# A change to a kernel

A Trainium2 kernel in raw Bass. Each change is traced through the code before it is run; then its result is given, and at the end why.

## The inputs

From the reference program:

~~~python
kernel_name = 'mk_flamingo_gated_d2_seqx_r2_8e8914'
~~~

The reference program's inputs, by name, type and shape:

~~~text
x: float32 [2, 2048, 512]
ctx_1024: float32 [2, 154, 512]
mask_Bx1xSxS2_ik1: int32 [2, 1, 2048, 154]
g_xattn: float32 [2]
g_ffn: float32 [2]
L0_xattn_wq: float32 [512, 512]
L0_xattn_wk: float32 [512, 512]
L0_xattn_wv: float32 [512, 512]
L0_xattn_wo: float32 [512, 512]
L0_xattn_bq: float32 [512]
L0_xattn_bk: float32 [512]
L0_xattn_bv: float32 [512]
L0_xattn_bo: float32 [512]
L0_ffn_gate_w: float32 [512, 64]
L0_ffn_shared_gate_w: float32 [512, 1]
L0_ffn_shared_gate_up_w: float32 [512, 2048]
L0_ffn_shared_down_w: float32 [1024, 512]
L0_ffn_expert_gate_up_w: float32 [64, 512, 512]
L0_ffn_expert_down_w: float32 [64, 256, 512]
L1_xattn_wq: float32 [512, 512]
L1_xattn_wk: float32 [512, 512]
L1_xattn_wv: float32 [512, 512]
L1_ffn_W_Q: float32 [512, 512]
L1_ffn_W_K: float32 [512, 512]
L1_ffn_W_O: float32 [512, 512]
L1_ffn_W_inv: float32 [512, 512]
L1_ffn_V_fwd: float32 [8, 512, 64]
L1_ffn_W_fwd: float32 [8, 512, 64]
L1_ffn_U_fwd: float32 [8, 512, 64]
L1_ffn_b_fwd: float32 [8, 512]
L1_ffn_V_inv: float32 [8, 512, 64]
L1_ffn_W_inv_exp: float32 [8, 512, 64]
L1_ffn_U_inv: float32 [8, 512, 64]
L1_ffn_b_inv: float32 [8, 512]
L1_ffn_router_w1: float32 [512, 512]
L1_ffn_router_b1: float32 [512]
L1_ffn_router_w2: float32 [8, 512]
L1_ffn_router_b2: float32 [8]
L1_ffn_alpha_bi: float32 []
L1_ffn_expert_bias: float32 [8]
~~~

## The kernel

This version passes the check below. Parts that the changes do not touch are left out, as marked.

~~~python
from contextlib import ExitStack
import concourse.bass as bass
from concourse import mybir
F32, F16, BF16 = mybir.dt.float32, mybir.dt.float16, mybir.dt.bfloat16
U32 = mybir.dt.uint32
ALU, ACT = mybir.AluOpType, mybir.ActivationFunctionType
AX = mybir.AxisListType
P = 128
D = 512
KT = D // P
BATCH, SEQ, CTX = 2, 2048, 154
T = BATCH * SEQ
BLK = 512
TPB = BLK // P
NBB = SEQ // BLK
HEADS, HD = 16, 32
HH = HEADS // 2
REM = CTX - P
HG = P // HD
E, TOPK, CAP = 64, 8, 256
SLOTS = E * CAP
EI = 256
IS = 1024
FB = IS // P
RH, KE, RR = 512, 8, 64
KR = KE * RR
WS = 256.0
EPS = 1e-5
BIG = 65536.0
EPL = 16
class Engine:
    def __init__(self, eng, sem):
        self.eng, self.sem, self.n = eng, sem, 0
    def mark(self, ins):
        ins.then_inc(self.sem, 1)
        self.n += 1
        return (self.sem, self.n)
    def need(self, *tokens):
        for sem, value in tokens:
            self.eng.wait_ge(sem, value)
class Port:
    def __init__(self, sem):
        self.sem, self.n = sem, 0
    def mark(self, ins):
        ins.then_inc(self.sem, 16)
        self.n += 16
        return (self.sem, self.n)
class SoftPort:
    def __init__(self, sem, per_turn):
        self.sem, self.per_turn, self.n, self.base = sem, per_turn, 0, 0
    def turn(self, g):
        self.base = g * self.per_turn
    def mark(self, ins):
        ins.then_inc(self.sem, 16)
        self.n += 16
        return (self.sem, self.base + self.n)
class Ring:
    def __init__(self, bufs):
        self.bufs = bufs
        self.reset()
    def reset(self):
        self.free, self.was, self.at = [()] * len(self.bufs), [()] * len(self.bufs), 0
    def take(self):
        i = self.at % len(self.bufs)
        self.at += 1
        free = self.free[i]
        assert free is not None, "taken before its last user gave it back"
        self.was[i], self.free[i] = free, None
        return self.bufs[i], i, free
    def give(self, i, *tokens):
        self.free[i] = tokens
class Core:
    def __init__(self, nc, ctx):
        self.nc, self.ctx = nc, ctx
        self.sems, self.ports, self.soft = [], [], []
        self.engines = []
        for name, engine in (("tensor", nc.tensor), ("scalar", nc.scalar), ("vector", nc.vector),
                             ("gpsimd", nc.gpsimd), ("sync", nc.sync)):
            sem = ctx.enter_context(nc.semaphore(f"s_{name}"))
            self.engines.append(Engine(engine, sem))
            self.sems.append(sem)
        self.pe, self.act, self.vec, self.pool, self.sp = self.engines
        self.idle = ctx.enter_context(nc.sbuf_tensor("idle", [P, 2], F32))
        nc.gpsimd.memset(self.idle[:, :], 0.0)
    def port(self, name):
        sem = self.ctx.enter_context(self.nc.semaphore(name))
        self.sems.append(sem)
        self.ports.append(Port(sem))
        return self.ports[-1]
    def soft_port(self, name, per_turn):
        self.soft.append(SoftPort(self.ctx.enter_context(self.nc.semaphore(name)), per_turn))
        return self.soft[-1]
    def meet(self):
        for p in self.ports:
            if p.n:
                self.sp.need((p.sem, p.n))
        for p in self.soft:
            if p.n:
                assert p.n == p.per_turn
                self.pool.need((p.sem, p.base + p.n))
        if any(p.n for p in self.soft):
            self.nc.gpsimd.tensor_tensor(self.idle[:, 0:1], self.idle[:, 1:2], self.idle[:, 1:2], ALU.add)
        self.nc.all_engine_barrier()
        for sem in self.sems:
            self.nc.sync.sem_clear(sem)
        self.nc.all_engine_barrier()
        for e in self.engines:
            e.n = 0
        for p in self.ports + self.soft:
            p.n = 0
def split3(c, out, lhs, rhs, ks, start=True, stop=True):
    n = len(ks)
    for i, k in enumerate(ks):
        for j, (a, b) in enumerate(((0, 0), (0, 1), (1, 0))):
            mm = c.nc.tensor.matmul(out, lhs(a, k), rhs(b, k), start=start and i == 0 and j == 0,
                                    stop=stop and i == n - 1 and j == 2)
    return mm
def load_split(c, stage, port, dst, src, after=()):
    c.sp.need(*after)
    got = port.mark(c.nc.sync.dma_start(stage, src))
    c.act.need(got)
    hi = c.act.mark(c.nc.scalar.activation(dst(0), stage, ACT.Copy, scale=WS))
    c.vec.need(hi, got)
    return (c.vec.mark(c.nc.vector.scalar_tensor_tensor(dst(1), stage, WS, dst(0), ALU.mult, ALU.subtract)),)
class NormBuffers:
    def __init__(self, c, ctx, tag, banks, turned=2, nx=3):
        nc = c.nc
        sb = lambda n, s, d: ctx.enter_context(nc.sbuf_tensor(f"{tag}_{n}", s, d))
# ... lines 129 to 138 left out
    def reset(self):
        for r in (self.x, self.z, self.zs, self.zT):
            r.reset()
def load_tokens(c, nb, src, row):
    x, i, free = nb.x.take()
    c.sp.need(*free)
    got = nb.px[i].mark(c.nc.sync.dma_start(
        x[:, :, :], src[bass.ds(row, BLK), :].rearrange("(t p) d -> p t d", p=P)))
    return x, i, got
def statistics(c, K, nb, w):
    nc, x = c.nc, w["x"]
# ... lines 150 to 155 left out
    c.act.need(tok)
    sd = c.act.mark(nc.scalar.activation(nb.sd[:, :], nb.mv[:, :, 1], ACT.Sqrt, bias=K.eps[:, 0:1]))
    c.vec.need(sd)
    w["rstd"] = c.vec.mark(nc.vector.reciprocal(nb.rstd[:, :], nb.sd[:, :]))
    w["zT"], w["zi"], w["zT_free"] = nb.zT.take()
    w["turned"] = []
def halves(c, nb, w, t, low):
    nc = c.nc
    z, i, free = nb.z.take()
    c.vec.need(w["rstd"], *free)
    w["x_done"] = c.vec.mark(nc.vector.tensor_scalar(z[:, :], w["x"][:, t, :], nb.mv[:, t, 0:1],
                                                     nb.rstd[:, t:t + 1], ALU.subtract, ALU.mult))
    zs, j, free = nb.zs.take()
    c.act.need(w["x_done"], *free)
    hi = c.act.mark(nc.scalar.copy(zs[:, 0, :], z[:, :]))
    low.need(hi)
    lo = low.mark(low.eng.tensor_tensor(zs[:, 1, :], z[:, :], zs[:, 0, :], ALU.subtract))
    nb.z.give(i, lo)
    w["zs", t] = (zs, j, lo)
# ... lines 175 to 177 left out
    bank, bi, free = nb.banks.take()
# ... lines 179 to 191 left out
def place(h):
    return (h % HG) * (HH // HG) + h // HG
class Consts:
    pass
def constants(c, ctx, I):
    nc, K = c.nc, Consts()
    sb = lambda n, s, d: ctx.enter_context(nc.sbuf_tensor(n, s, d))
    K.id32, K.id16, K.eps = sb("id32", [P, P], F32), sb("id16", [P, P], F16), sb("eps", [P, 1], F32)
    K.gates, K.tg, K.tgw = sb("gates", [P, 4], F32), sb("tg", [P, 4], F32), sb("tgw", [P, 4], F32)
    pg = c.port("gates_in")
    tok = c.pool.mark(nc.gpsimd.memset(K.id32[:, :], 0.0))
    c.pool.need(tok)
    tok = c.pool.mark(nc.gpsimd.affine_select(out=K.id32[:, :], in_=K.id32[:, :], compare_op=ALU.not_equal,
                                              fill=1.0, base=0, pattern=[[-1, P]], channel_multiplier=1))
    c.vec.need(tok)
    c.vec.mark(nc.vector.tensor_copy(K.id16[:, :], K.id32[:, :]))
    c.vec.mark(nc.vector.memset(K.eps[:, :], EPS))
    for i, g in enumerate((I["g_xattn"], I["g_ffn"])):
        got = pg.mark(nc.sync.dma_start(K.gates[:, 2 * i:2 * i + 2],
                                        g.rearrange("(a n) -> a n", a=1).broadcast_to([P, 2])))
        c.sp.need(got)
    c.act.need(got)
    tok = c.act.mark(nc.scalar.activation(K.tg[:, :], K.gates[:, :], ACT.Tanh))
    c.vec.need(tok)
    c.vec.mark(nc.vector.tensor_scalar(K.tgw[:, :], K.tg[:, :], 1.0 / WS, None, ALU.mult))
    c.meet()
    return K
def attention(c, K, I, layer, src, dst, R=None, oute=None):
    nc = c.nc
    L0 = layer == 0
    with ExitStack() as ctx:
        sb = lambda n, s, d: ctx.enter_context(nc.sbuf_tensor(f"at{layer}_{n}", s, d))
        port = lambda n: c.port(f"at{layer}_{n}")
        gen = Ring([ctx.enter_context(nc.psum_tensor(f"at{layer}_g{i}", [P, 512], F32)) for i in range(2)])
        trp = Ring([ctx.enter_context(nc.psum_tensor(f"at{layer}_t{i}", [P, 512], F32)) for i in range(2)])
        S = ctx.enter_context(nc.psum_tensor(f"at{layer}_S", [P, HH, 256], F32))
        nrm = NormBuffers(c, ctx, f"at{layer}", gen, turned=1, nx=4 if L0 else 3)
        wq = sb("wq", [P, 2, KT, D], F16)
        wk, wv = sb("wk", [P, KT, D], F32), sb("wv", [P, KT, D], F32)
        kctx = sb("kctx", [P, KT, CTX], F32)
        rctx = sb("rctx", [P, KT, P], F32)
        KTn = sb("KT", [P, KT, CTX], F32)
        V = sb("V", [P, HEADS, P], F32)
        VR = sb("VR", [P, KT, P], F32)
        qT = Ring([sb(f"qT{i}", [P, KT, BLK], F32) for i in range(2)])
        s = Ring([sb(f"s{i}", [P, HH, CTX], F32) for i in range(3)])
        prob = Ring([sb(f"p{i}", [P, HH * (P + HD)], F32) for i in range(2)])
        pT = Ring([sb(f"pT{i}", [P, HH + 2, BLK], F32) for i in range(2)])
        mx, sm, rs = (Ring([sb(f"{n}{i}", [P, HH], F32) for i in range(3)]) for n in ("mx", "sm", "rs"))
        pw, pk, pv, pc, pr = (port(n) for n in ("wq", "wk", "wv", "kctx", "rctx"))
        pst = [port(f"st{i}") for i in range(len(nrm.x.bufs))]
# ... lines 243 to 246 left out
        pv.mark(nc.sync.dma_start(wv[:, :, :], wv_d))
        if L0:
            wo = sb("wo", [P, 2, KT, D], F16)
            oT = Ring([sb(f"oT{i}", [P, 2, KT, BLK], F16) for i in range(1)])
            bq, bqs, bk = sb("bq", [P, KT], F32), sb("bqs", [P, KT], F32), sb("bk", [P, KT], F32)
            bv, bo, tbo = sb("bv", [P, D], F32), sb("bo", [P, D], F32), sb("tbo", [P, D], F32)
            limi = [sb(f"mi{i}", [P, TPB, CTX], mybir.dt.int32) for i in range(1)]
            lim = Ring([sb(f"lim{i}", [P, TPB, CTX], F32) for i in range(2)])
            pb, pm = port("bias"), port("mask")
            stage1 = qT.bufs[1]
            load_split(c, stage1[:, :, :], port("wo"), lambda h: wo[:, h, :, :],
# ... lines 258 to 261 left out
            for dstb, n in ((bv, "bv"), (bo, "bo")):
                got = pb.mark(nc.sync.dma_start(dstb[:, :], I[f"L0_xattn_{n}"].rearrange("(a n) -> a n", a=1)
                                                .broadcast_to([P, D])))
            c.vec.need(got)
            c.vec.mark(nc.vector.tensor_scalar(bqs[:, :], bq[:, :], HD ** -0.5, None, ALU.mult))
            c.vec.mark(nc.vector.tensor_scalar(tbo[:, :], bo[:, :], K.tg[:, 0:1], None, ALU.mult))
        else:
            oF = Ring([sb(f"oF{i}", [P, KT, BLK], F32) for i in range(1)])
        c.vec.mark(nc.vector.memset(V[:, :, :], 0.0))
        c.vec.mark(nc.vector.memset(VR[:, :, :], 0.0))
        for b in prob.bufs:
            c.pool.mark(nc.gpsimd.memset(b[:, :], 0.0))
        if not L0:
            rb = ReturnBuffers(c, ctx)
        c.meet()
        with nc.Fori(0, BATCH) as g:
            for r in (gen, trp, qT, s, prob, pT, mx, sm, rs, *((oT, lim) if L0 else (oF,))):
                r.reset()
            nrm.reset()
            if not L0:
                rb.turn(g)
            gotc = pc.mark(nc.sync.dma_start(kctx[:, :, :], I["ctxT"][bass.ds(g, 1), :, :]
# ... lines 284 to 287 left out
            def load(b):
                row = g * SEQ + b * BLK
                x, xi, got = load_tokens(c, nrm, src, row)
                w = blocks[b] = dict(x=x, xi=xi, got=got, row=row, tile=g * (SEQ // P) + b * TPB)
                if L0:
                    c.sp.need(*mask_free[0])
                    w["mask"] = pm.mark(nc.sync.dma_start(limi[0][:, :, :], I["mask"][bass.ds(row, BLK), :]
                                                          .rearrange("(t p) n -> p t n", p=P)))
            mask_free = [()]
            def limits(b):
                l, li, free = lim.take()
                c.vec.need(blocks[b]["mask"], *free)
                a = c.vec.mark(nc.vector.tensor_scalar(l[:, :, :], limi[0][:, :, :], 0.0, None, ALU.not_equal))
                mask_free[0] = (a,)
                c.vec.need(a)
                a = c.vec.mark(nc.vector.tensor_scalar(l[:, :, :], l[:, :, :], 1e30, -1e30, ALU.mult, ALU.add))
                c.vec.need(a)
                a = c.vec.mark(nc.vector.tensor_scalar(l[:, :, :], l[:, :, :], 100.0, None, ALU.add))
                blocks[b]["m"] = (l, li, a)
            def gather_returns_begin(b):
                begin_returns(c, R, rb, blocks[b])
            def gather_returns(b, t):
                gather_tile(c, rb, oute, blocks[b], t)
            def add_returns(b, t):
                add_tile(c, rb, blocks[b], t)
            def stats(b):
                statistics(c, K, nrm, blocks[b])
            def turn_z(b, t):
                turn_tile(c, K, nrm, blocks[b], t)
            def prepare(b, t):
                w = blocks[b]
                halves(c, nrm, w, t, c.vec)
                w["x_ready"] = w["x_done"]
                if L0:
                    c.pool.need(w["x_done"])
                    w["x_ready"] = c.pool.mark(nc.gpsimd.tensor_tensor(w["x"][:, t, :], w["x"][:, t, :],
                                                                       tbo[:, :], ALU.add))
            def project(b, m):
                w = blocks[b]
                if m == 0:
                    w["q"], w["qi"], free = qT.take()
                    c.act.need(*free)
                    c.pe.need(*w["turned"])
                bank, bi, free = gen.take()
                c.pe.need(*free)
                mm = split3(c, bank[:, :], lambda h, k: wq[:, h, k, m * P:(m + 1) * P],
                            lambda h, k: w["zT"][:, h, k, :], range(KT))
                tok = c.pe.mark(mm)
                c.act.need(tok)
                sc = HD ** -0.5 / WS
                if L0:
                    out = c.act.mark(nc.scalar.activation(w["q"][:, m, :], bank[:, :], ACT.Identity,
                                                          bias=bqs[:, m:m + 1], scale=sc))
                else:
                    out = c.act.mark(nc.scalar.activation(w["q"][:, m, :], bank[:, :], ACT.Copy, scale=sc))
                gen.give(bi, out)
                w["q_ready"] = out
                if m == KT - 1:
                    nrm.zT.give(w["zi"], tok)
            score_free = [()]
            def scores(b, u, t):
                w = blocks[b]
                c.pe.need(w["q_ready"], *score_free[0])
                for h in range(HH):
                    o, m = HD * (h % HG), 2 * u + h // HG
                    mm = nc.tensor.matmul(S[:, place(h), 0:CTX], w["q"][o:o + HD, m, t * P:(t + 1) * P],
                                          KTn[o:o + HD, m, :], start=True, stop=True)
                tok = c.pe.mark(mm)
                if (u, t) == (1, TPB - 1):
                    qT.give(w["qi"], tok)
                sb_, si, free = s.take()
                c.vec.need(*free)
                mxb, mi, free = mx.take()
                c.vec.need(*free)
                smb, smi, free = sm.take()
                c.vec.need(*free)
                rsb, ri, free = rs.take()
                c.vec.need(*free)
                c.vec.need(tok)
                if L0:
                    l, li, lt = w["m"]
                    c.vec.need(lt)
                    a = c.vec.mark(nc.vector.scalar_tensor_tensor(
                        sb_[:, :, :], S[:, :, 0:CTX], -100.0,
                        l[:, t:t + 1, :].broadcast_to([P, HH, CTX]), ALU.max, ALU.min))
                    score_free[0] = (a,)
                    if (u, t) == (1, TPB - 1):
                        lim.give(li, a)
                    c.vec.need(a)
                    top = c.vec.mark(nc.vector.tensor_reduce(mxb[:, :], sb_[:, :, :], AX.X, ALU.max))
                    c.pool.need(top)
                    sub = c.pool.mark(nc.gpsimd.tensor_tensor(
                        sb_[:, :, :], sb_[:, :, :], mxb[:, :, None].broadcast_to([P, HH, CTX]), ALU.subtract))
                else:
                    top = c.vec.mark(nc.vector.tensor_reduce(mxb[:, :], S[:, :, 0:CTX], AX.X, ALU.max))
                    c.vec.need(top)
                    sub = c.vec.mark(nc.vector.tensor_tensor(
                        sb_[:, :, :], S[:, :, 0:CTX], mxb[:, :, None].broadcast_to([P, HH, CTX]), ALU.subtract))
                    score_free[0] = (sub,)
                mx.give(mi, sub)
                return dict(b=b, u=u, t=t, s=sb_, si=si, sm=smb, smi=smi, rs=rsb, ri=ri, sub=sub)
            def exponentials(v):
                c.act.need(v["sub"])
                v["ex"] = c.act.mark(nc.scalar.activation(v["s"][:, :, :], v["s"][:, :, :], ACT.Exp))
            def probabilities(v):
                sb_, smb, rsb = v["s"], v["sm"], v["rs"]
                pb_, v["pi"], free = prob.take()
                c.pool.need(*free)
                v["p"] = pb_
                c.vec.need(v["ex"])
                a = c.vec.mark(nc.vector.tensor_reduce(smb[:, :], sb_[:, :, :], AX.X, ALU.add))
                c.vec.need(a)
                r = c.vec.mark(nc.vector.reciprocal(rsb[:, :], smb[:, :]))
                sm.give(v["smi"], r)
                c.pool.need(r)
                main = pb_[:, 0:HH * P].rearrange("p (h n) -> p h n", h=HH)
                rem = pb_[:, HH * P:].rearrange("p (j r n) -> p r j n", r=HG, n=HD)
                srem = sb_[:, :, P:CTX].rearrange("p (r j) n -> p r j n", r=HG)
                rrem = rsb[:, :].rearrange("p (r j) -> p r j", r=HG)[:, :, :, None]
                nc.gpsimd.tensor_tensor(main, sb_[:, :, 0:P], rsb[:, :, None].broadcast_to([P, HH, P]), ALU.mult)
                tok = c.pool.mark(nc.gpsimd.tensor_tensor(rem[:, :, :, 0:REM], srem,
                                                          rrem.broadcast_to([P, HG, HH // HG, REM]), ALU.mult))
                s.give(v["si"], tok)
                rs.give(v["ri"], tok)
                v["p_ready"] = tok
            def turn(v):
                w, u, t = blocks[v["b"]], v["u"], v["t"]
                if t == 0:
                    w["pT", u] = (*pT.take(), [])
                ptb, _, pT_free, outs = w["pT", u]
                c.pe.need(v["p_ready"])
                for j0 in range(0, HH + 2, 4):
                    n = min(4, HH + 2 - j0)
                    bank, bi, free = trp.take()
                    c.pe.need(*free)
                    for j in range(n):
                        mm = nc.tensor.transpose(bank[:, j * P:(j + 1) * P],
                                                 v["p"][:, (j0 + j) * P:(j0 + j + 1) * P], K.id32[:, :])
                    tok = c.pe.mark(mm)
                    e = c.vec if j0 == 8 else c.act
                    e.need(tok, *pT_free)
                    dst_ = ptb[:, j0:j0 + n, t * P:(t + 1) * P]
                    srcb = bank[:, 0:n * P].rearrange("p (j n) -> p j n", j=n)
                    out = e.mark(nc.vector.tensor_copy(dst_, srcb) if j0 == 8 else nc.scalar.copy(dst_, srcb))
                    trp.give(bi, out)
                    outs.append(out)
                prob.give(v["pi"], tok)
            def values(b, u, gi):
                w = blocks[b]
                ptb, pti, _, ready = w["pT", u]
                c.pe.need(*ready)
                if (u, gi) == (0, 0):
                    w["o"], w["oi"], free = (oT if L0 else oF).take()
                    c.act.need(*free)
                    c.vec.need(*(oT if L0 else oF).was[w["oi"]])
                    w["o_ready"] = []
                grp = 2 * u + gi
                bank, bi, free = gen.take()
                c.pe.need(*free)
                for j in range(HG):
                    nc.tensor.matmul(bank[:, :], V[:, grp * HG + j, :],
                                     ptb[:, place(gi * HG + j), :],
                                     start=(j == 0), stop=False)
                tok = c.pe.mark(nc.tensor.matmul(bank[:, :], VR[:, grp, :], ptb[:, HH + gi, :],
                                                 start=False, stop=True))
                c.act.need(tok)
                if L0:
                    hi = c.act.mark(nc.scalar.copy(w["o"][:, 0, grp, :], bank[:, :]))
                    c.vec.need(hi)
                    out = c.vec.mark(nc.vector.tensor_tensor(w["o"][:, 1, grp, :], bank[:, :],
                                                             w["o"][:, 0, grp, :], ALU.subtract))
                else:
                    out = c.act.mark(nc.scalar.copy(w["o"][:, grp, :], bank[:, :]))
# ... lines 461 to 464 left out
            def finish(b, tiles):
# ... lines 466 to 468 left out
                for t in tiles:
                    bank, bi, free = gen.take()
                    c.pe.need(*free)
                    if L0:
                        mm = split3(c, bank[:, :], lambda h, k: w["o"][:, h, k, t * P:(t + 1) * P],
                                    lambda h, k: wo[:, h, k, :], range(KT))
# ... lines 475 to 480 left out
                    out = c.vec.mark(nc.vector.scalar_tensor_tensor(
                        x[:, t, :], bank[:, :], K.tgw[:, 0:1] if L0 else K.tg[:, 1:2], x[:, t, :],
                        ALU.mult, ALU.add))
                    gen.give(bi, out)
                if TPB - 1 not in tiles:
                    return
                (oT if L0 else oF).give(w["oi"], tok)
                c.sp.need(out)
                st = pst[xi].mark(nc.sync.dma_start(
# ... lines 490 to 494 left out
            for m in range(KT):
                bank, bi, free = gen.take()
                c.pe.need(*free)
                for k in range(KT):
                    mm = nc.tensor.matmul(bank[:, 0:CTX], wk[:, k, m * P:(m + 1) * P], kctx[:, k, :],
                                          start=(k == 0), stop=(k == KT - 1))
                tok = c.pe.mark(mm)
                c.vec.need(tok)
                if L0:
                    out = c.vec.mark(nc.vector.tensor_scalar(KTn[:, m, :], bank[:, 0:CTX], bk[:, m:m + 1],
                                                             None, ALU.add))
                else:
                    out = c.vec.mark(nc.vector.tensor_copy(KTn[:, m, :], bank[:, 0:CTX]))
                gen.give(bi, out)
            for rem in range(2):
# ... lines 510 to 516 left out
                for h in range(HG):
# ... lines 518 to 520 left out
                    i_ = bank[:, :].rearrange("p (g h n) -> p g h n", g=KT, h=HG)[rows, :, h, :]
                    if L0:
                        b_ = bv[:, :].rearrange("p (g h n) -> p g h n", g=KT, h=HG)[rows, :, h, :]
                        out = c.vec.mark(nc.vector.tensor_tensor(o, i_, b_, ALU.add))
                    else:
                        out = c.vec.mark(nc.vector.tensor_copy(o, i_))
                gen.give(bi, out)
            c.pe.need(out)
            UPB = 2 * TPB
            units = [(b, u, t) for b in range(NBB) for u in range(2) for t in range(TPB)]
            steps = len(units) + 9
            tasks = {n: [] for n in range(-1, steps)}
            def plan(n, f, *args):
                tasks[max(n, -1)].append((f, args))
            for b in range(NBB):
                n = b * UPB
                if b:
                    plan(n - (15 if L0 else 10), load, b)
                if L0:
                    plan(n - 7, limits, b)
                else:
                    plan(n - 10, gather_returns_begin, b)
                    for t in range(TPB):
                        plan(n + (-10, -9, -7, -6)[t], gather_returns, b, t)
                        plan(n + (-8, -7, -6, -5)[t], add_returns, b, t)
                early = 6 if L0 else 0
                plan(n - 5 - early, stats, b)
                for t in range(TPB):
                    plan(n - 4 + t // 2 - early, prepare, b, t)
                    plan(n - 3 + t // 2 - early, turn_z, b, t)
                for m in range(KT):
                    plan(n + ((-8, -7, -6, -5) if L0 else (-2, -2, -1, -1))[m], project, b, m)
                for u in range(2):
                    for gi in range(2):
                        plan(n + TPB * (u + 1) + 3 + gi, values, b, u, gi)
                for t in range(TPB):
                    plan(n + UPB + 5 + (min(t, 2) if L0 else 0), finish, b, [t])
            for f, args in tasks[-1]:
                f(*args)
            v = {}
            for n in range(steps):
                if n - 3 in v:
                    turn(v[n - 3])
                if n - 2 in v:
                    probabilities(v[n - 2])
                if n < len(units):
                    v[n] = scores(*units[n])
                if n - 1 in v:
                    exponentials(v[n - 1])
                for f, args in tasks[n]:
                    f(*args)
            c.meet()
class Routing:
    def __init__(self, nc, ctx):
        sb = lambda n, s, d: ctx.enter_context(nc.sbuf_tensor(n, s, d))
        self.slots = sb("slots", [P, T // P, TOPK], U32)
        self.weights = sb("weights", [P, T // P, TOPK], F32)
def shared_and_route(c, K, I, R, src, dst, zrows, ids):
    nc = c.nc
    with ExitStack() as ctx:
        sb = lambda n, s, d: ctx.enter_context(nc.sbuf_tensor(f"sh_{n}", s, d))
        port = lambda n: c.port(f"sh_{n}")
        ps = lambda n, s: ctx.enter_context(nc.psum_tensor(f"sh_{n}", s, F32))
        gen = Ring([ps(f"g{i}", [P, 512]) for i in range(3)])
        gu = Ring([ps(f"gu{i}", [P, 2, 512]) for i in range(2)])
        LG = ps("LG", [P, TPB, E + 1])
        nrm = NormBuffers(c, ctx, "sh", gen)
        wgu, wdn = sb("wgu", [P, 2, KT, 2 * IS], F16), sb("wdn", [P, 2, FB, D], F16)
        wgt = sb("wgt", [P, 2, KT, E + 1], F16)
        actT = sb("actT", [P, 2, FB, BLK], F16)
        act32 = Ring([sb(f"a{i}", [P, BLK], F32) for i in range(2)])
        silu = Ring([sb(f"si{i}", [P, BLK], F32) for i in range(2)])
        stage = nrm.x.bufs
        pw, pst, pz, psc = port("w"), [port(f"st{i}") for i in range(3)], port("z"), [c.soft_port(f"sh_sc{i}", 16 * TPB * TOPK * NBB // 2) for i in range(2)]
        pzs = [port(f"zs{i}") for i in range(2)]
        tri, ones = sb("tri", [P, P], BF16), sb("ones", [P, P], BF16)
        one32 = sb("one32", [P, P], F32)
        iexp, iexpi = sb("iexp", [P, E], F32), sb("iexpi", [P, E], mybir.dt.int32)
        tokf, toki = sb("tokf", [P, TPB], F32), sb("toki", [P, TPB], mybir.dt.int32)
        tokb = Ring([sb(f"tk{i}", [P, TPB], F32) for i in range(2)])
        count, countb, sum4 = sb("count", [P, E], F32), sb("countb", [P, E], BF16), sb("sum4", [P, E], F32)
        ex, rep = sb("ex", [P, TPB, E], F32), sb("rep", [P, TPB, E], F32)
        M = sb("M", [P, TPB, E], BF16)
        top, idx, idxf = sb("top", [P, TPB, TOPK], F32), sb("idx", [P, TPB, TOPK], U32), sb("idxf", [P, TPB, TOPK], F32)
        mx, sm, rs = sb("mx", [P, TPB], F32), sb("sm", [P, TPB], F32), sb("rs", [P, TPB], F32)
        w8, slot, far = sb("w8", [P, TPB, TOPK], F32), sb("slot", [P, TPB, E], F32), sb("far", [P, TPB, E], F32)
        eq, slotk = sb("eq", [P, TPB, TOPK, E], F32), sb("slotk", [P, TPB, TOPK], F32)
        kept = sb("kept", [P, TPB, TOPK], F32)
        slotu = Ring([sb(f"su{i}", [P, TPB, TOPK], U32) for i in range(2)])
        sg = sb("sg", [P, TPB], F32)
        wgu_d = I["L0_ffn_shared_gate_up_w"].rearrange("(k p) n -> p k n", p=P)
        wdn_d = I["L0_ffn_shared_down_w"].rearrange("(k p) n -> p k n", p=P)
        last = ()
        for n in range(4):
# ... lines 615 to 620 left out
        load_split(c, stage[0][:, :, 0:E + 1], pw, lambda h: wgt[:, h, :, :],
                   I["gates65"].rearrange("(k p) n -> p k n", p=P), after=last)
        a = c.pool.mark(nc.gpsimd.memset(one32[:, :], 1.0))
        c.pool.need(a)
        a = c.pool.mark(nc.gpsimd.affine_select(out=one32[:, :], in_=one32[:, :], compare_op=ALU.is_gt, fill=0.0,
                                                base=0, pattern=[[1, P]], channel_multiplier=-1))
        b = c.pool.mark(nc.gpsimd.iota(iexpi[:, :], pattern=[[CAP, E]], base=0, channel_multiplier=0))
        b = c.pool.mark(nc.gpsimd.iota(toki[:, :], pattern=[[P, TPB]], base=0, channel_multiplier=1))
        c.vec.need(a, b)
        c.vec.mark(nc.vector.tensor_copy(tri[:, :], one32[:, :]))
# ... lines 631 to 639 left out
        with nc.Fori(0, BATCH) as g:
# ... lines 641 to 643 left out
            for q in psc:
                q.turn(g)
            blocks, held = {}, dict(route=(), scat=(), actT=(), LG=(), pos=())
            def load(b):
                row = g * SEQ + b * BLK
                x, xi, got = load_tokens(c, nrm, src, row)
                blocks[b] = dict(x=x, xi=xi, got=got, row=row)
            def keep_rows(b, t):
                w = blocks[b]
                halves(c, nrm, w, t, c.vec)
                zs, j, lo = w["zs", t]
                c.sp.need(lo)
                w["stored", t] = pzs[j].mark(nc.sync.dma_start(
                    zrows[bass.ds(w["row"] + t * P, P), :], zs[:, :, :].rearrange("p h d -> p (h d)")))
            def turn_rows(b, t):
                turn_tile(c, K, nrm, blocks[b], t, stored=(blocks[b]["stored", t],))
            def logits(b):
                w = blocks[b]
                c.pe.need(*w["turned"], *held["LG"])
                for t in range(TPB):
                    mm = split3(c, LG[:, t, :], lambda h, k: w["zT"][:, h, k, t * P:(t + 1) * P],
                                lambda h, k: wgt[:, h, k, :], range(KT))
                w["logits"] = c.pe.mark(mm)
            def choose(b):
                w = blocks[b]
                v = nc.vector
                c.vec.need(w["logits"], *held["route"])
                a = c.vec.mark(v.tensor_reduce(mx[:, :], LG[:, :, 0:E], AX.X, ALU.max))
                c.vec.need(a)
                a = c.vec.mark(v.tensor_tensor(ex[:, :, :], LG[:, :, 0:E], mx[:, :, None].broadcast_to([P, TPB, E]),
                                               ALU.subtract))
                c.act.need(a, w["logits"])
                e1 = c.act.mark(nc.scalar.activation(ex[:, :, :], ex[:, :, :], ACT.Exp, scale=1.0 / WS))
                e2 = c.act.mark(nc.scalar.activation(sg[:, :], LG[:, :, E], ACT.Exp, scale=-1.0 / WS))
                held["LG"] = (a, e2)
                c.vec.need(e1)
                for t in range(TPB):
                    a = c.vec.mark(v.max(top[:, t, :], ex[:, t, :]))
                c.vec.need(a)
                for t in range(TPB):
                    c.vec.mark(v.max_index(idx[:, t, :], top[:, t, :], ex[:, t, :]))
                    a = c.vec.mark(v.match_replace(rep[:, t, :], top[:, t, :], ex[:, t, :], -1.0))
                b_ = c.vec.mark(v.tensor_reduce(sm[:, :], top[:, :, :], AX.X, ALU.add))
                c.vec.need(a)
                w["chosen"] = c.vec.mark(v.tensor_scalar(M[:, :, :], rep[:, :, :], 0.0, None, ALU.is_lt))
                c.vec.mark(v.tensor_scalar(idxf[:, :, :], idx[:, :, :], float(CAP), None, ALU.mult))
                c.vec.need(b_)
                a = c.vec.mark(v.reciprocal(rs[:, :], sm[:, :]))
                c.vec.need(a, e2)
                c.vec.mark(v.tensor_tensor(w8[:, :, :], top[:, :, :], rs[:, :, None].broadcast_to([P, TPB, TOPK]),
                                           ALU.mult))
                a = c.vec.mark(v.tensor_scalar(sg[:, :], sg[:, :], 1.0, None, ALU.add))
                c.vec.need(a)
                a = c.vec.mark(v.reciprocal(sg[:, :], sg[:, :]))
                c.vec.need(a)
                w["sg"] = c.vec.mark(v.tensor_scalar(sg[:, :], sg[:, :], K.tgw[:, 2:3], None, ALU.mult))
            def positions(b):
                w = blocks[b]
# ... lines 702 to 712 left out
                c.vec.need(tok)
                a = c.vec.mark(v.tensor_tensor(slot[:, :, :], pos, iexp[:, None, :].broadcast_to([P, TPB, E]), ALU.add))
                b_ = c.vec.mark(v.tensor_scalar(far[:, :, :], pos, float(CAP), BIG, ALU.is_ge, ALU.mult))
                gen.give(bi, b_)
                c.vec.need(b_)
                a = c.vec.mark(v.tensor_tensor(slot[:, :, :], slot[:, :, :], far[:, :, :], ALU.max))
                d = c.vec.mark(v.tensor_reduce(sum4[:, :], M[:, :, :].rearrange("p t e -> p e t"), AX.X, ALU.add))
                c.vec.need(d)
                d = c.vec.mark(v.tensor_tensor(count[:, :], count[:, :], sum4[:, :], ALU.add))
                c.vec.need(d)
                d = c.vec.mark(v.tensor_copy(countb[:, :], count[:, :]))
                held["pos"] = (d,)
                shape = [P, TPB, TOPK, E]
                a = c.vec.mark(v.tensor_tensor(eq[:, :, :, :], iexp[:, None, None, :].broadcast_to(shape),
                                               idxf[:, :, :, None].broadcast_to(shape), ALU.is_equal))
                c.vec.need(a)
                a = c.vec.mark(v.tensor_tensor(eq[:, :, :, :], eq[:, :, :, :],
                                               slot[:, :, None, :].broadcast_to(shape), ALU.mult))
                c.vec.need(a)
                a = c.vec.mark(v.tensor_reduce(slotk[:, :, :], eq[:, :, :, :], AX.X, ALU.add))
                c.vec.need(a)
                su, si, free = slotu.take()
                c.vec.need(*free)
                tk, ti, free = tokb.take()
# ... lines 737 to 741 left out
                c.vec.need(a)
                c.vec.mark(v.tensor_scalar(tokf[:, :], tokf[:, :], float(BLK), None, ALU.add))
                k = c.vec.mark(v.tensor_scalar(kept[:, :, :], slotk[:, :, :], BIG, K.tg[:, 2:3], ALU.is_lt, ALU.mult))
                c.vec.need(k)
                k = c.vec.mark(v.tensor_tensor(R.weights[:, tl, :], w8[:, :, :], kept[:, :, :], ALU.mult))
                held["route"] = (k, tok)
                c.pool.need(a)
                for t in range(TPB):
                    for j in range(TOPK):
                        s_ = psc[si].mark(nc.gpsimd.indirect_dma_start(
                            ids, bass.IndirectOffsetOnAxis(su[:, t, j:j + 1], 0), tk[:, t:t + 1], None,
                            bounds_check=SLOTS - 1, oob_is_err=False))
                slotu.give(si, s_)
                tokb.give(ti, s_)
            def up(b, f):
# ... lines 757 to 771 left out
                a = c.vec.mark(nc.vector.scalar_tensor_tensor(a_[:, :], bank[:, 1, :], 1.0 / WS, si_[:, :],
                                                              ALU.mult, ALU.mult))
                gu.give(bi, s_, a)
                silu.give(sii, a)
# ... lines 776 to 780 left out
            def low(b):
                a_, ai, hi, f = blocks[b]["a"]
                c.vec.need(hi)
                lo = c.vec.mark(nc.vector.tensor_tensor(actT[:, 1, f, :], a_[:, :], actT[:, 0, f, :], ALU.subtract))
                act32.give(ai, lo)
                blocks[b]["lo"] = lo
            def down(b):
# ... lines 788 to 790 left out
                for t in range(TPB):
# ... lines 792 to 797 left out
                    out = c.vec.mark(nc.vector.scalar_tensor_tensor(x[:, t, :], bank[:, :], sg[:, t:t + 1],
                                                                    x[:, t, :], ALU.mult, ALU.add))
                    gen.give(bi, out)
                held["actT"] = (tok,)
# ... lines 802 to 834 left out
def experts(c, K, I, zrows, ids, oute):
    nc = c.nc
    with ExitStack() as ctx:
        sb = lambda n, s, d: ctx.enter_context(nc.sbuf_tensor(f"ex_{n}", s, d))
        port = lambda n: c.port(f"ex_{n}")
        ps = lambda n, s: ctx.enter_context(nc.psum_tensor(f"ex_{n}", s, F32))
        NS = CAP // P
        EK = EI // P
# ... lines 843 to 852 left out
        xT = Ring([sb(f"xT{i}", [P, 2, KT, CAP], F16) for i in range(2)])
        silu, a32 = (Ring([sb(f"{n}{i}", [P, EK, CAP], F32) for i in range(2)]) for n in ("si", "a"))
        aT = Ring([sb(f"aT{i}", [P, 2, EK, CAP], F16) for i in range(2)])
        o32 = Ring([sb(f"oo{i}", [P, NS, D], F32) for i in range(2)])
# ... lines 857 to 860 left out
        bank, _, free = tr.take()
# ... lines 862 to 866 left out
        with nc.Fori(0, E // EPL) as g:
# ... lines 868 to 871 left out
            ci = c.vec.mark(nc.vector.tensor_copy(cols[:, :], idxu[:, bass.ds(g * (EPL * NS), EPL * NS)]))
            ex = {}
            def fetch(e):
                q = ex[e] = {}
                q["s1"], q["i1"], free = st1.take()
                c.sp.need(*free)
# ... lines 878 to 886 left out
                for s in range(NS):
# ... lines 888 to 890 left out
                    n = e * NS + s
                    gx = px[xi].mark(nc.gpsimd.indirect_dma_start(
                        x[:, :, :, :].rearrange("p h k n -> p (h k n)"), None, zrows,
                        bass.IndirectOffsetOnAxis(cols[:, n:n + 1], 0)))
                    q["x"].append((x, xi, gx))
            def split_weights(e):
                q = ex[e]
                q["w1"], q["j1"], free = w1.take()
                c.act.need(q["g1"], *free)
                q["w1r"] = []
                for k in range(0, KT, 2):
# ... lines 902 to 904 left out
                    q["w1r"].append(c.vec.mark(nc.vector.scalar_tensor_tensor(
                        q["w1"][:, 1, k:k + 2, :], q["s1"][:, k:k + 2, :], WS, q["w1"][:, 0, k:k + 2, :],
                        ALU.mult, ALU.subtract)))
                st1.give(q["i1"], q["w1r"][-1])
                q["w2"], q["j2"], free = w2.take()
# ... lines 910 to 912 left out
                q["w2r"] = c.vec.mark(nc.vector.scalar_tensor_tensor(
                    q["w2"][:, 1, :, :], q["s2"][:, :, :], WS, q["w2"][:, 0, :, :], ALU.mult, ALU.subtract))
                st2.give(q["i2"], q["w2r"])
            def turn_rows(e):
                q = ex[e]
                xt, q["xti"], xT_free = xT.take()
                q["xT"], q["xTr"] = xt, []
# ... lines 920 to 934 left out
            def up(e):
                q = ex[e]
                bank, bi, free = gu.take()
                c.pe.need(*q["xTr"], *q["w1r"], *free)
                for f in range(2 * EK):
                    mm = split3(c, bank[:, f // EK, (f % EK) * CAP:(f % EK + 1) * CAP],
                                lambda h, k: q["w1"][:, h, k, f * P:(f + 1) * P],
                                lambda h, k: q["xT"][:, h, k, :], range(KT))
                q["up"] = tok = c.pe.mark(mm)
                w1.give(q["j1"], tok)
                xT.give(q["xti"], tok)
                q["bank"], q["bi"] = bank, bi
            def activate(e):
                q = ex[e]
                si_, sii, free = silu.take()
                c.act.need(q["up"], *free)
                G, U = (q["bank"][:, j, :].rearrange("p (k n) -> p k n", k=EK) for j in range(2))
# ... lines 952 to 954 left out
                a = c.vec.mark(nc.vector.scalar_tensor_tensor(a_[:, :, :], U, 1.0 / WS, si_[:, :, :],
                                                              ALU.mult, ALU.mult))
                gu.give(q["bi"], s_, a)
                silu.give(sii, a)
# ... lines 959 to 962 left out
                q["aTr"] = c.vec.mark(nc.vector.tensor_tensor(at[:, 1, :, :], a_[:, :, :], at[:, 0, :, :],
                                                              ALU.subtract))
                a32.give(ai, q["aTr"])
                q["aT"], q["ati"] = at, ati
            def down(e):
                q = ex[e]
                c.pe.need(q["aTr"], q["w2r"])
                o, oi, free = o32.take()
# ... lines 971 to 1007 left out
class ReturnBuffers:
    def __init__(self, c, ctx):
        nc = c.nc
        sb = lambda n, s, d: ctx.enter_context(nc.sbuf_tensor(f"rt_{n}", s, d))
        self.rows = Ring([sb(f"g{i}", [P, TOPK, D], F32) for i in range(2)])
        self.slots, self.weights = sb("at", [P, TPB, TOPK], U32), sb("w", [P, TPB, TOPK], F32)
        self.ports = [c.soft_port(f"rt_p{i}", 16 * TOPK * TPB * NBB // 2) for i in range(2)]
        for b in self.rows.bufs:
            c.vec.mark(nc.vector.memset(b[:, :, :], 0.0))
    def turn(self, g):
        self.rows.reset()
        self.gathered, self.added = (), ()
        for q in self.ports:
            q.turn(g)
def begin_returns(c, R, rb, w):
    nc = c.nc
    c.vec.need(*rb.gathered, *rb.added)
    w["slots"] = c.vec.mark(nc.vector.tensor_copy(rb.slots[:, :, :], R.slots[:, bass.ds(w["tile"], TPB), :]))
    w["weights"] = c.vec.mark(nc.vector.tensor_copy(rb.weights[:, :, :], R.weights[:, bass.ds(w["tile"], TPB), :]))
def gather_tile(c, rb, oute, w, t):
    buf, bi, free = rb.rows.take()
    c.pool.need(w["slots"], *free)
    for k in range(TOPK):
        tok = rb.ports[bi].mark(c.nc.gpsimd.indirect_dma_start(
            buf[:, k, :], None, oute, bass.IndirectOffsetOnAxis(rb.slots[:, t, k:k + 1], 0),
            bounds_check=SLOTS - 1, oob_is_err=False))
    rb.gathered = (tok,)
    w["rows", t] = (buf, bi, tok)
def add_tile(c, rb, w, t):
    x = w["x"]
    buf, bi, tok = w["rows", t]
    c.vec.need(w["got"], w["weights"], tok)
    for k in range(TOPK):
        a = c.vec.mark(c.nc.vector.scalar_tensor_tensor(x[:, t, :], buf[:, k, :], rb.weights[:, t, k:k + 1],
                                                        x[:, t, :], ALU.mult, ALU.add))
        c.vec.need(a)
    rb.rows.give(bi, a)
    rb.added = (a,)
def fused_experts(c, K, I, src, dst):
    nc = c.nc
    PS = 1.0 / 64.0
    with ExitStack() as ctx:
        sb = lambda n, s, d: ctx.enter_context(nc.sbuf_tensor(f"fe_{n}", s, d))
        port = lambda n: c.port(f"fe_{n}")
        ps = lambda n, s: ctx.enter_context(nc.psum_tensor(f"fe_{n}", s, F32))
# ... lines 1053 to 1055 left out
        NJ = 2 * KR // P
# ... lines 1057 to 1068 left out
        sel32, sel = sb("sel32", [2 * KE, NJ, P], F32), sb("sel", [2 * KE, NJ, P], F16)
        lg, ex = sb("lg", [P, TPB, 2, KE], F32), sb("exr", [P, TPB, 2, KE], F32)
        mx, sm, rs = (sb(n, [P, TPB, 2], F32) for n in ("mx", "sm", "rs"))
        wr = sb("wr", [P, TPB, 2, KE], F32)
        wT = Ring([sb(f"wT{i}", [2 * KE, 2, BLK], F16) for i in range(2)])
# ... lines 1074 to 1085 left out
        small(r2[:, :, :], I["L1_ffn_router_w2T"].rearrange("(k p) m -> p k m", p=P))
        with nc.allow_non_contiguous_dma(reason="a bias by feature, once"):
            small(b1[:, :], I["L1_ffn_router_b1"].rearrange("(k p) -> p k", p=P))
        row = lambda n, w: I["L1_ffn_" + n].rearrange("(a n) -> a n", a=1).broadcast_to([P, w])
# ... lines 1090 to 1093 left out
        def fetch(name):
            b, i, free = xs.take()
            c.sp.need(*free)
            return b, i, pl[3 + i].mark(nc.sync.dma_start(b[:, :, :], view(name)))
# ... lines 1098 to 1140 left out
        bank, bi, free = gen.take()
# ... lines 1142 to 1172 left out
            def load(b):
                row_ = g * SEQ + b * BLK
                x, xi, got = load_tokens(c, nrm, src, row_)
                blocks[b] = dict(x=x, xi=xi, got=got, row=row_)
# ... lines 1177 to 1191 left out
            def halve(b):
                w = blocks[b]
                c.act.need(w["scan"], *held["czs"])
                for k in range(KT):
                    hi = c.act.mark(nc.scalar.copy(czs[:, 0, k, :], w["cz"][:, k, :]))
                    c.pool.need(hi)
                    w["czs"] = c.pool.mark(nc.gpsimd.tensor_tensor(czs[:, 1, k, :], w["cz"][:, k, :],
                                                                   czs[:, 0, k, :], ALU.subtract))
                w["cz_used"] = (w["czs"],)
# ... lines 1201 to 1368 left out
def program(nc, I, out):
    scratch = lambda n, s, d: nc.dram_tensor(n, s, d, kind="Internal").ap()
# ... lines 1371 to 1373 left out
    with ExitStack() as ctx:
        c = Core(nc, ctx)
        K = constants(c, ctx, I)
        R = Routing(nc, ctx)
# ... lines 1378 to 1380 left out
        attention(c, K, I, 1, xp, x3, R=R, oute=oute)
# ... lines 1382 to 1408 left out
def kernel(**inputs):
    import concourse.bacc as _bacc
    from concourse.bass_utils import run_bass_kernel_spmd as _run
    nc = _bacc.Bacc("TRN2", target_bir_lowering=False, num_devices=1)
    arrays = layout(inputs)
    I = {n: nc.dram_tensor(n, v.shape, mybir.dt.from_np(v.dtype), kind="ExternalInput").ap()
         for n, v in arrays.items()}
    out = nc.dram_tensor("out", (T, D), F32, kind="ExternalOutput").ap()
    program(nc, I, out)
    r = _run(nc, [arrays], core_ids=[0])
    return r.results[0]["out"].reshape(BATCH, SEQ, D)
~~~

## The check

Each version is built for the chip and then run in the instruction-level simulator with its race detector on. The run must end, and the outputs must be finite and agree with the reference within bounds. A version can fail by a data race, a semaphore race, a deadlock, NaN or inf, wrong values, a read of memory that it has not written, or a refusal by the build. The simulator fills memory that was never written with NaN and refuses most reads of bytes that still belong to an earlier tile.

## Change 1, to the kernel above

~~~diff
--- before.py
+++ after.py
@@ -356,11 +356,11 @@
                 if (u, t) == (1, TPB - 1):
                     qT.give(w["qi"], tok)
                 sb_, si, free = s.take()
-                c.vec.need(*free)
+                (c.vec if L0 else c.act).need(*free)
                 mxb, mi, free = mx.take()
                 c.vec.need(*free)
                 smb, smi, free = sm.take()
-                c.vec.need(*free)
+                c.act.need(*free)
                 rsb, ri, free = rs.take()
                 c.vec.need(*free)
                 c.vec.need(tok)
@@ -375,31 +375,29 @@
                         lim.give(li, a)
                     c.vec.need(a)
                     top = c.vec.mark(nc.vector.tensor_reduce(mxb[:, :], sb_[:, :, :], AX.X, ALU.max))
-                    c.pool.need(top)
-                    sub = c.pool.mark(nc.gpsimd.tensor_tensor(
-                        sb_[:, :, :], sb_[:, :, :], mxb[:, :, None].broadcast_to([P, HH, CTX]), ALU.subtract))
                 else:
                     top = c.vec.mark(nc.vector.tensor_reduce(mxb[:, :], S[:, :, 0:CTX], AX.X, ALU.max))
-                    c.vec.need(top)
-                    sub = c.vec.mark(nc.vector.tensor_tensor(
-                        sb_[:, :, :], S[:, :, 0:CTX], mxb[:, :, None].broadcast_to([P, HH, CTX]), ALU.subtract))
-                    score_free[0] = (sub,)
-                mx.give(mi, sub)
-                return dict(b=b, u=u, t=t, s=sb_, si=si, sm=smb, smi=smi, rs=rsb, ri=ri, sub=sub)
+                c.vec.need(top)
+                neg = c.vec.mark(nc.vector.tensor_scalar(mxb[:, :], mxb[:, :], -1.0, None, ALU.mult))
+                return dict(b=b, u=u, t=t, s=sb_, si=si, mx=mxb, mi=mi, sm=smb, smi=smi, rs=rsb, ri=ri, neg=neg)
             def exponentials(v):
-                c.act.need(v["sub"])
-                v["ex"] = c.act.mark(nc.scalar.activation(v["s"][:, :, :], v["s"][:, :, :], ACT.Exp))
+                c.act.need(v["neg"])
+                for h in range(HH):
+                    v["ex"] = c.act.mark(nc.scalar.activation(
+                        v["s"][:, h, :], v["s"][:, h, :] if L0 else S[:, h, 0:CTX], ACT.Exp,
+                        bias=v["mx"][:, h:h + 1], accum_out=v["sm"][:, h:h + 1]))
+                mx.give(v["mi"], v["ex"])
+                if not L0:
+                    score_free[0] = (v["ex"],)
             def probabilities(v):
                 sb_, smb, rsb = v["s"], v["sm"], v["rs"]
                 pb_, v["pi"], free = prob.take()
                 c.pool.need(*free)
                 v["p"] = pb_
                 c.vec.need(v["ex"])
-                a = c.vec.mark(nc.vector.tensor_reduce(smb[:, :], sb_[:, :, :], AX.X, ALU.add))
-                c.vec.need(a)
                 r = c.vec.mark(nc.vector.reciprocal(rsb[:, :], smb[:, :]))
                 sm.give(v["smi"], r)
-                c.pool.need(r)
+                c.pool.need(r, v["ex"])
                 main = pb_[:, 0:HH * P].rearrange("p (h n) -> p h n", h=HH)
                 rem = pb_[:, HH * P:].rearrange("p (j r n) -> p r j n", r=HG, n=HD)
                 srem = sb_[:, :, P:CTX].rearrange("p (r j) n -> p r j n", r=HG)
@@ -565,8 +563,8 @@
                     probabilities(v[n - 2])
                 if n < len(units):
                     v[n] = scores(*units[n])
-                if n - 1 in v:
-                    exponentials(v[n - 1])
+                if n - (1 if L0 else 0) in v:
+                    exponentials(v[n - (1 if L0 else 0)])
                 for f, args in tasks[n]:
                     f(*args)
             c.meet()
~~~

### Trace

1. Hunks in order.
 - Top of `scores`: the wait on `s.take()`'s token moves to ACT for layer 1 and stays on Vector for layer 0. The wait on `sm.take()`'s token moves from Vector to ACT.
 - Rest of `scores`: the Pool subtract (layer 0) and Vector subtract (layer 1) go, and `neg` negates `mxb` in place. Layer 1's `score_free[0] = (sub,)` and `mx.give(mi, sub)` leave.
 - `exponentials`: one ACTIVATE becomes eight, with `bias=v["mx"][:, h:h + 1]` and `accum_out=v["sm"][:, h:h + 1]`. Layer 1 reads `S` directly. `mx.give` and layer 1's `score_free` land here.
 - `probabilities`: the sum reduction goes; Pool waits for `r` and `v["ex"]`.
 - Step loop: layer 1 runs `exponentials(v[n])` in the same step as `scores(n)`.

2. Ring bookkeeping. `mx` has 3 buffers. Layer 0: unit 0 takes buffer 0 at step 0 and gives it at step 1; unit 3 takes it at step 3. Unit 17 takes buffer 2 at step 17, last used by unit 14 and given at step 15. Unit 31 takes at step 31 and gives at step 32, where `n - 1 in v` still holds; `steps` is 41. Layer 1 gives in the taking step. `sm` and `s` of unit n go back in `probabilities` at step n+2, ahead of `scores(n+3)`. The assertion in `take` never fires. At step 32 layer 1 looks for `32 in v`, which is absent, so nothing is repeated.

3. `mx` bytes. Vector's reduce writes `mxb`, `c.vec.need(top)` orders the in-place negation, and `c.act.need(v["neg"])` orders the bias reads. That explicit wait matters because the Trainium skill's VectorE page measured stale same-engine read-after-write without a semaphore. Does the next reduction overwrite a bias still being read? Unit n+3 waits on Vector for `free`, which is now the last ACTIVATE's token of unit n. ScalarE is strict FIFO and its counter reaches that value only after all eight increments.

4. `s` in layer 0. Vector's `scalar_tensor_tensor` writes it behind `(c.vec if L0 else c.act).need(*free)`, the Pool token of unit n-3. The reduce waits for `a`, `neg` waits for `top`, and ACT waits for `neg`, so the in-place exponential follows both. Pool's readers now have `c.pool.need(r, v["ex"])`.

5. `s` in layer 1. Vector no longer touches it; ACT is the only writer. The previous reader is Pool's pair of multiplies, whose token is that of the second. The first multiply has no mark of its own, but the strict Pool queue serves the same partitions on the same cores in order, and this pair is unaltered. ACT itself waits for the token before the eight writes. Heads 0..7 times 154 columns fill the whole buffer before Pool reads, so no unwritten byte is read.

6. `sm`. Writers are eight `[P, 1]` columns, covering `HH` = 8. Prior reader: Vector's `reciprocal` of unit n-3, token `r`, awaited by `c.act.need(*free)`. New reader: `reciprocal` behind `c.vec.need(v["ex"])`, where `ex` is head 7's token, so all eight have counted. Could the accumulator output add to old or NaN contents? The activation-table page says it adds the results along the free dim into the engine's accumulator. It does not state how an instruction initialises that accumulator, so a carry-over between heads is a residual doubt; no printed line passes old `sm` bytes as an input.

7. PSUM `S`, layer 1. `S` is 8 × 256 × 4 = 8 KiB, four banks; `gen` and `trp` take the other four. Vector's `tensor_reduce` of all heads finishes before `neg`, hence before ACT reads. Does PE write unit n+1 too soon? `score_free[0] = (v["ex"],)` is set at step n after `scores(n)`, and `scores(n+1)` waits for it. Had `exponentials` stayed one step late, the token would be stale; the loop change to offset 0 closes exactly that. PE's wait also covers Vector's read through ACT's wait on `neg`. In layer 0, `score_free[0] = (a,)` remains and nothing later reads `S`.

8. Deadlock. Every new wait names a token already issued earlier in trace order. Step 10, layer 1: ACT's `need` for `s` is Pool's token from `probabilities(7)` at step 9; that needed `prob` back from `turn(5)` at step 8; its ACT copies were already queued. ACT then waits for `neg(10)`, which depends on PE `scores(10)`, which depends on `ex(9)`, all earlier. No cycle forms. Rings and `score_free` restart inside each `Fori` trip, and `meet` clears the counters after a barrier.

9. Removed waits. `c.pool.need(top)` served only the removed subtract. `need(a)` for the sum served the removed reduce, replaced by `ex`. Pool previously reached `ex` through `r`; it now waits directly too. Layer 0's Pool addition to `x` keeps its own `c.pool.need(w["x_done"])`. Left-out parts of `values` and `finish` are not among the changed regions.

10. Values and legality. ACTIVATE computes `func(scale * in + bias)` with scale 1, so exp(s − max) is unchanged, including a fully masked row: −1e30 + 1e30 = 0, exp 1. The sum over 154 fp32 columns differs only in rounding order. Operands are fp32; a per-partition SBUF pointer bias, PSUM input and accumulator output are all allowed on ScalarE. `Exp` is not `Copy`, so the bias has no special handling. The PSUM read lies inside one bank, as each head's 1 KiB slot does.

11. Weighing. No certain fault emerged. The riskiest new access is ACT's reading of `S` in layer 1 against the next unit's matmuls, closed by `score_free[0] = (v["ex"],)` together with the offset-0 call. The remaining doubt is accumulator initialisation, which would show as wrong values. The forecast is that the version passes.

Verdict before the run: it passes the check (chance of passing: 87 in 100).

### Result

The version passed the check.

## Why change 1 passed

A near version failed with a data race:

~~~text
PsumBankConflict: PSUM bank conflict (core 0): DVE READ(at1_S) and the earlier PE WRITE(at1_S) both use PSUM bank 4, partitions 0-31, and nothing orders them: the earlier instruction is PE instruction #10422 and engine DVE is only synchronized with PE instructions through #10417.
Prior Instruction I-10298 :  PE Matmult out=[dt.float32@at1_S_set+256:[[2048, 128], [1, 154]]] in=[dt.float32@at1_KT_set+154:[[616, 32], [1, 154]], dt.float32@at1_qT0_set+640:[[2048, 32], [1, 128]]] start_tensor_calc=True stop_tensor_calc=True tile_size=(32, 128) tile_position=(0, 0) 
[cut]
~~~

From that version to this one:

~~~diff
--- before.py
+++ after.py
@@ -564,6 +564,6 @@
                 if n < len(units):
                     v[n] = scores(*units[n])
-                if n - 1 in v:
-                    exponentials(v[n - 1])
+                if n - (1 if L0 else 0) in v:
+                    exponentials(v[n - (1 if L0 else 0)])
                 for f, args in tasks[n]:
                     f(*args)
~~~

Layer 1 could most easily have broken at the score banks `S`. The change makes the Exp read `S` itself, so `score_free[0] = (v["ex"],)` is now set inside `exponentials`. PE takes that token in `c.pe.need(w["q_ready"], *score_free[0])`. With `exponentials(v[n - (1 if L0 else 0)])`, layer 1 runs `exponentials` for unit n in step n, before `scores` of unit n+1. That token also covers Vector's maximum, because ACT first waits for `neg`, which follows `top`.

The near version called `exponentials(v[n - 1])` after `scores`. At step 1 `score_free[0]` was still `()`, so PE started unit 1 while nothing held it behind unit 0's readers. The message fits: the matmul reads `at1_qT0_set+640` (m=1, t=1) and writes `at1_S_set+256` (place 1), which is head 4 of unit 1. DVE is synchronized through PE #10417; if that is unit 0's last matmul, head 4 of unit 1 is #10422, as reported. The DVE read is then likely unit 0's `tensor_reduce`.

The deciding rule, in the message and on the PSUM page, is that two engines' accesses to one bank and quadrant must be ordered.

The trace in hindsight. The forecast was right, and step 7 decided it: it named the `S` hazard, the `score_free` token and the offset-0 call, and said what a call one step late would do, which the near version's run then showed. The recounts hold: 32 units, 41 steps, four banks for `S`, and unit 10's `s` buffer last used by unit 7. Step 6 left open how the accumulator output starts for each head; the pass settles it for the simulator, not for the chip. No step leaned on left-out lines.

To carry over. When a read of a PSUM tile moves to a later function, check that the token freeing the tile is set before the next writer's wait is emitted, starting with the second unit, where the token may still be empty.
